# A change to a kernel

A Trainium2 kernel in raw Bass. Each change is traced through the code before it is run; then its result is given, and at the end why.

## The inputs

From the reference program:

~~~python
kernel_name = 'mk_early_fusion_embed_d2_tok_img1024_r4_9e9d65'
~~~

The reference program's inputs, by name, type and shape:

~~~text
x: float32 [32, 3, 128, 128]
x_txt: int32 [32, 128]
L0_tok_W: float32 [768, 256]
L0_tok_b: float32 [256]
L0_txt_weight: float32 [50257, 256]
L0_attn_wq: float32 [256, 256]
L0_attn_wk: float32 [256, 256]
L0_attn_wv: float32 [256, 256]
L0_ffn_w_up: float32 [1024, 256]
L0_ffn_w_down: float32 [256, 1024]
L1_attn_omega: float32 [1, 1, 512]
L1_attn_Win: float32 [1024, 256]
L1_attn_Wl: float32 [512, 512]
L1_attn_bl: float32 [512]
L1_attn_Wv: float32 [512, 512]
L1_attn_bv: float32 [512]
L1_attn_Wout: float32 [256, 512]
L1_ffn_router_indices: int32 [512, 2]
L1_ffn_routing_weights: float32 [512, 8]
L1_ffn_gate_up_proj: float32 [8, 256, 512]
L1_ffn_gate_up_proj_bias: float32 [8, 512]
L1_ffn_down_proj: float32 [8, 256, 256]
L1_ffn_down_proj_bias: float32 [8, 256]
~~~

## The kernel

This version passes the check below. Parts that the changes do not touch are left out, as marked.

~~~python
from contextlib import ExitStack
import concourse.bass as bass
from concourse import mybir
ALU = mybir.AluOpType
ACT = mybir.ActivationFunctionType
F32 = mybir.dt.float32
F32R = mybir.dt.float32r
I32 = mybir.dt.int32
U32 = mybir.dt.uint32
AX_X = mybir.AxisListType.X
P = 128
NB = 32
D = 256
DC = D // P
N_IMG = 64
N_TXT = 128
T = N_IMG + N_TXT
KP = 3 * 16 * 16
KPC = KP // P
FF = 1024
FC = FF // P
G = NB // 2
TILES = 3
GT = TILES * P
DI = 512
IC = DI // P
# ... lines 27 to 31 left out
MT = 512
LIMIT = 7.0
ALPHA = 1.702
def wait(eng, sem, count):
    if isinstance(count, int) and count <= 0:
        return
    eng.wait_ge(sem, count)
# ... lines 39 to 43 left out
def part_a(nc, W, io, consts):
    with ExitStack() as ctx:
        def sb(name, shape, dt=F32):
            return ctx.enter_context(nc.sbuf_tensor(name, shape, dt))
        def sem(name):
            return ctx.enter_context(nc.semaphore(name))
        stage = sb("weight_stage", [P, 4 * DI])
# ... lines 51 to 54 left out
        tok_h, tok_l = sb("tokW_hi", [P, KPC, D], F32R), sb("tokW_lo", [P, KPC, D], F32R)
        qk_h, qk_l = sb("qk_hi", [P, DC, D], F32R), sb("qk_lo", [P, DC, D], F32R)
        wv_h, wv_l = sb("wv_hi", [P, DC, D], F32R), sb("wv_lo", [P, DC, D], F32R)
        up_w = sb("ternary_up", [P, DC, FF], F32R)
        dn_w = sb("ternary_down", [P, FC, D], F32R)
        mask = sb("causal_mask", [P, TILES, D])
        patches = sb("patches", [P, KPC, P])
        pat_h, pat_l = sb("patches_hi", [P, KPC, P], F32R), sb("patches_lo", [P, KPC, P], F32R)
        emb = sb("embedded", [P, 2, TILES, D])
        stats, moments = sb("ln_stats", [P, TILES, 6]), sb("ln_moments", [P, TILES, 2])
        ve, rstd = sb("ln_var_eps", [P, TILES]), sb("ln_rstd", [P, TILES])
        xn = sb("x_normed", [P, TILES, D])
        xT_h, xT_l = sb("xT_hi", [P, DC, GT], F32R), sb("xT_lo", [P, DC, GT], F32R)
        tT_h, tT_l = sb("tT_hi", [P, DC, GT], F32R), sb("tT_lo", [P, DC, GT], F32R)
        v_h, v_l = sb("v_hi", [P, TILES, D], F32R), sb("v_lo", [P, TILES, D], F32R)
        prob = sb("probs", [P, TILES, D])
# ... lines 71 to 76 left out
        den2, scale2 = sb("ln2_den", [P, TILES]), sb("ln2_scale", [P, TILES])
# ... lines 78 to 83 left out
        act_h, act_l = sb("gelu_hi", [P, FC, GT], F32R), sb("gelu_lo", [P, FC, GT], F32R)
        flat_act = act[:].rearrange("p a b -> p (a b)")
# ... lines 86 to 97 stand in the diff
        XT = ps[:, 0:2, :]
        SC = ps[:, 2:4, :].rearrange("p a b -> p (a b)")
        VO = ps[:, 4:6, :].rearrange("p a b -> p (a b)")
        ident, ones, halfpow = consts.ident, consts.ones, consts.halfpow
        s = {}
        for name in """tern_in stage_in0 stage_in1 ids_in0 ids_in1 w_hi w_lo w_abs_parts w_abs w_alpha w_alpha_ps w_sum w_sign const_in mask_zero mask_ready
                merge_ps qk_in qk_ready
                patch_in patch_hi patch_lo tok_done emb_img text_in0 text_in1 ln_stats ln_aggr ln_ve ln_rstd ln_out xT_done
                x_hi x_lo t_done t_hi t_lo v_done v_hi v_lo score_done max_done negmax_done exp_done pT_done pT_hi
# ... lines 107 to 119 stand in the diff
                chunks.append((src[:, a:b], flat(hi)[:, a:b], flat(lo)[:, a:b], b - a))
# ... lines 121 to 132 stand in the diff
            def step(g, sl, half):
                if prepare is not None and isinstance(g, int):
                    prepare(g)
                for kind, k in order:
                    off = offset.get(kind, 1)
                    if not isinstance(g, int) or 0 <= g + off < G:
# ... lines 139 to 141 left out
            with eng.Fori(1, G // 2 - 2) as half_:
                step(2 * half_, 0, half_)
# ... lines 144 to 154 stand in the diff
                n, k = n - 1, k + FC
            if isinstance(n, int) and n < 0:
                return
            if k in lo_vector:
                eng.wait_ge(s["ffn_lo_v"], len(lo_vector) * n + lo_vector.index(k) + 1)
# ... lines 160 to 166 left out
        def _(sp):
            def prepare(g):
                if g == -4:
                    sp.dma_start(vec[:], io["vectors"]).then_inc(s["vec_in"], 16)
                if g == 1:
                    sp.wait_ge(s["c8"], 1)
# ... lines 173 to 196 stand in the diff
                    sp.dma_start(wk, io["wk"]).then_inc(s["qk_in"], 16)
                    sp.dma_start(bias_tok[:], io["tokb"]).then_inc(s["const_in"], 16)
                for n in tern_of.get(g, ()):
                    sp.wait_ge(s["w_lo"], 3)
                    wait(sp, s["w_sum"], 2 * n)
                    sp.dma_start(stage[:], tern[n][0]).then_inc(s["tern_in"], 16)
            def piece(kind, k, n, sl, half):
                if kind == "patch_load":
                    wait(sp, s["patch_lo"], n)
                    wait(sp, s["patch_hi"], n)
                    sp.dma_start(patches[:], io["patches"][n]).then_inc(s["patch_in"], 16)
                if kind == "ids_load":
                    wait(sp, text_in[sl], 32 * half)
                    sp.dma_start(ids[:, sl, :], io["ids"][n]).then_inc(ids_in[sl], 16)
                if kind == "h2" and k == TILES - 1:
                    sp.wait_ge(s["h2_done"], TILES * (n + 1))
                    for j in range(2):
                        sp.dma_start(io["h2"][2 * n + j, 0:N_IMG, :],
                                     h[j * N_IMG:(j + 1) * N_IMG, sl, 0, :]).then_inc(s["stored"], 16)
# ... lines 216 to 221 stand in the diff
            nc.gpsimd.memset(mask[:], 0.0).then_inc(s["mask_zero"], 1)
            pool.wait_ge(s["mask_zero"], 1)
            nc.gpsimd.affine_select(out=mask[:, 0, :], in_=mask[:, 0, :], compare_op=ALU.is_ge, fill=MASKED,
                                    base=0, pattern=[[-1, D]], channel_multiplier=1).then_inc(s["mask_zero"], 1)
            pool.wait_ge(s["mask_zero"], 2)
            nc.gpsimd.affine_select(out=mask[:, 0, 0:N_IMG], in_=mask[:, 0, 0:N_IMG], compare_op=ALU.is_ge,
# ... lines 228 to 234 left out
            def piece(kind, k, n, sl, half):
                if kind == "gather":
                    pool.wait_ge(ids_in[sl], 16 * (half + 1))
                    wait(pool, s["h1_done"], n - 1)
# ... lines 239 to 263 left out
                if kind == "root2":
# ... lines 265 to 267 left out
                    nc.gpsimd.tensor_scalar(pair[:, 1, :], moments2[:, :, 1], LN_EPS, None,
                                            ALU.add).then_inc(s["ln2_pair"], 1)
                    pool.wait_ge(s["ln2_pair"], n + 1)
                    nc.gpsimd.tensor_tensor(roots[:], pair[:], halfpow[:, 0:1, 0:TILES].to_broadcast([P, 2, TILES]),
                                            ALU.pow).then_inc(s["ln2_roots"], 1)
            run(pool, piece)
# ... lines 274 to 280 stand in the diff
                    nc.scalar.activation(soft[:, 3, :], soft[:, 2, :], ACT.Ln).then_inc(s["c4"], 1)
                for n in chunks_of.get(g, ()):
                    _, hi_, _, cols = chunks[n]
                    sc.wait_ge(stage_in[n % 2], 16 * (n // 2 + 1))
                    nc.scalar.activation(hi_, stage_half[n % 2][:, 0:cols], ACT.Copy).then_inc(s["w_hi"], 1)
# ... lines 286 to 289 left out
            def hi(out, in_, done, got, freed, n):
                sc.wait_ge(got, n + 1)
                wait(sc, freed, n)
                nc.scalar.activation(out, in_, ACT.Copy).then_inc(done, 1)
# ... lines 294 to 303 left out
            def piece(kind, k, n, sl, half):
                if kind == "gelu":
# ... lines 306 to 310 left out
                    if k:
# ... lines 312 to 327 stand in the diff
                if kind == "exp":
                    sc.wait_ge(s["negmax_done"], n + 1)
                    wait(sc, s["rinv_done"], n)
                    for i in range(TILES):
                        last = nc.scalar.activation(prob[:, i, :], prob[:, i, :], ACT.Exp, bias=negmax[:, i:i + 1],
# ... lines 333 to 350 left out
        def _(v):
            def ternary(n):
# ... lines 353 to 373 left out
            def softplus():
# ... lines 375 to 379 left out
                nc.vector.tensor_scalar(soft[:, 2, :], soft[:, 1, :], 1.0, None, ALU.add).then_inc(s["c3"], 1)
                v.wait_ge(s["c3"], 1)
                v.wait_ge(s["c4"], 1)
                nc.vector.tensor_scalar(soft[:, 4, :], soft[:, 2, :], -1.0, None, ALU.add).then_inc(s["c5"], 1)
                v.wait_ge(s["c5"], 1)
                nc.vector.tensor_scalar(soft[:, 5, :], soft[:, 4, :], 0.0, None, ALU.is_equal).then_inc(s["c5"], 1)
                v.wait_ge(s["c5"], 2)
                nc.vector.tensor_tensor(soft[:, 4, :], soft[:, 4, :], soft[:, 5, :], ALU.add).then_inc(s["c5"], 1)
                nc.vector.tensor_tensor(soft[:, 3, :], soft[:, 3, :], soft[:, 5, :], ALU.add).then_inc(s["c5"], 1)
                v.wait_ge(s["c5"], 4)
                nc.vector.reciprocal(soft[:, 6, :], soft[:, 4, :]).then_inc(s["c6"], 1)
                nc.vector.tensor_tensor(soft[:, 2, :], soft[:, 1, :], soft[:, 3, :], ALU.mult).then_inc(s["c6"], 1)
                v.wait_ge(s["c6"], 2)
                nc.vector.tensor_tensor(soft[:, 0, :], soft[:, 2, :], soft[:, 6, :], ALU.mult).then_inc(s["c7"], 1)
                v.wait_ge(s["c7"], 1)
                nc.vector.scalar_tensor_tensor(out=soft[:, 1, :], in0=omega, scalar=0.0, in1=soft[:, 0, :], op0=ALU.max,
                                               op1=ALU.add).then_inc(s["c7"], 1)
# ... lines 397 to 403 stand in the diff
                    v.wait_ge(s["w_hi"], n + 1)
                    nc.vector.tensor_tensor(lo_, stage_half[n % 2][:, 0:cols], hi_.bitcast(F32),
                                            ALU.subtract).then_inc(s["w_lo"], 1)
                if g == -3:
                    v.wait_ge(s["qk_ready"], 1)
                    nc.vector.scalar_tensor_tensor(out=qk_l[:], in0=SC[:, 0:DC * D].rearrange("p (a b) -> p a b", a=DC),
                                                   scalar=float(D) ** -0.5, in1=qk_h[:].bitcast(F32), op0=ALU.mult,
                                                   op1=ALU.subtract).then_inc(s["qk_ready"], 1)
                    v.wait_ge(s["const_in"], 16)
                    v.wait_ge(s["mask_ready"], 1)
            def lo(out, in_, hi_, got, done, n):
                v.wait_ge(got, n + 1)
                nc.vector.tensor_tensor(out, in_, hi_, ALU.subtract).then_inc(done, 1)
            def piece(kind, k, n, sl, half):
# ... lines 418 to 427 left out
                if kind == "add":
# ... lines 429 to 431 left out
                    nc.vector.tensor_tensor(sqsum[:], sqsum[:], sq[:, k % DEEP, :], ALU.add).then_inc(s["sqsum_done"], 1)
# ... lines 433 to 441 left out
                if kind == "pT_split":
                    lo(pT_l[:], ps[:, 0:2, :].rearrange("p a b -> p (a b)")[:, 0:5 * P]
                       .rearrange("p (a b) -> p a b", a=5), pT_h[:].bitcast(F32), s["pT_hi"], s["pT_lo"], n)
                    nc.vector.reciprocal(rinv[:], rowsum[:]).then_inc(s["rinv_done"], 1)
                if kind == "patch_split":
                    v.wait_ge(s["patch_in"], 16 * (n + 1))
                    wait(v, s["tok_done"], n)
# ... lines 449 to 459 stand in the diff
                    settle(v)
                    for i in range(TILES):
                        last = nc.vector.tensor_tensor_reduce(prob[:, i, :], SC[:, i * D:(i + 1) * D], mask[:, i, :],
                                                              1.0, MASKED, ALU.add, ALU.max, rowmax[:, i:i + 1])
                    last.then_inc(s["max_done"], 1)
                    v.wait_ge(s["max_done"], n + 1)
                    nc.vector.tensor_scalar(negmax[:], rowmax[:], -1.0, None, ALU.mult).then_inc(s["negmax_done"], 1)
                if kind == "emb":
                    v.wait_ge(s["tok_done"], n + 1)
                    wait(v, s["h1_done"], n - 1)
                    nc.vector.tensor_tensor(emb[:, sl, 0, :], ps[:, 2, 0:D], bias_tok[:], ALU.add).then_inc(s["emb_img"], 1)
# ... lines 471 to 535 left out
        def _(pe):
# ... lines 537 to 550 left out
            def turn(x, done):
                for i in range(TILES):
                    for c in range(DC):
                        last = nc.tensor.transpose(XT[:, c, i * P:(i + 1) * P], x[:, i, c * P:(c + 1) * P], ident[:])
                last.then_inc(done, 1)
            def keys(x, k, i):
                if i < 2:
# ... lines 558 to 583 stand in the diff
                                     stop=True).then_inc(s["w_alpha_ps"], 1)
                if kind == "up":
                    if k < 2:
                        wait(pe, s["h2_done"], TILES * n - 1 + k)
                        pe.wait_ge(s["x2_lo"], n + 1)
                        if isinstance(n, int) and n == 0 and k == 0:
                            pe.wait_ge(s["w_sum"], 4)
# ... lines 591 to 668 left out
                if kind == "pv":
                    pe.wait_ge(s["pT_lo"], n + 1)
                    pe.wait_ge(s["v_lo"], n + 1)
                    terms = (((0, 0),), ((1, 0), (2, 1)), ((3, 0), (4, 2)))
# ... lines 673 to 683 left out
def part_b(nc, W, io, consts):
    TT = T // 4
    R_RES, R_RING = 12, 4
    SQRT_HALF = 0.5 ** 0.5
    with ExitStack() as ctx:
# ... lines 689 to 694 stand in the diff
        minus = sb("B_minus_same_batch", [P, P])
        first = sb("B_not_first_step", [P, 1])
# ... lines 697 to 700 left out
        xn = sb("B_normed", [P, 2, D])
# ... lines 702 to 706 left out
        stage = sb("B_stage", [P, 2, 4, DI])
# ... lines 708 to 710 left out
        hs = sb("B_states", [P, 2, 4, P])
        y = sb("B_y", [P, 2, 4, P])
# ... lines 713 to 718 stand in the diff
        def state(j, k):
            return ps[:, STATE + j % 2, k * P:(k + 1) * P]
        def previous(j, k):
            return state(j, k - 1) if k else state(j - 1, 3)
# ... lines 723 to 729 stand in the diff
        res_in = [ctx.enter_context(nc.semaphore("B_res_in%d" % q)) for q in range(8)]
        arrived = [ctx.enter_context(nc.semaphore("B_arrived%d" % q)) for q in range(4)]
# ... lines 732 to 753 left out
        def _(sp):
# ... lines 755 to 763 left out
            for i in range(FIRST, LAST):
                if has(i - 2):
# ... lines 766 to 768 left out
                    sp.dma_start(io["out"][:, 4 * j:4 * j + 4, :], res[:, j % R_RES, :]).then_inc(stored[j % 4], 16)
                if has(i + 9):
                    load(i + 9)
                if has(i + 2):
# ... lines 773 to 777 left out
                    for g in range(IC):
                        sp.dma_start(ring[g * NB:(g + 1) * NB, j % R_RING].rearrange("b r w c -> b (r w c)"),
                                     stage[:, j % 2, :, g * P:(g + 1) * P]).then_inc(arrived[j % 4], 16)
            for j in range(TT - 4, TT):
# ... lines 782 to 787 stand in the diff
                nc.gpsimd.affine_select(out=minus[:], in_=minus[:], compare_op=ALU.not_equal, fill=-1.0, base=apart,
                                        pattern=[[-1, P]], channel_multiplier=1).then_inc(s["minus_zero"], 1)
# ... lines 790 to 818 left out
                    nc.gpsimd.tensor_tensor(shift[:, j % 2:j % 2 + 1], nmean[:], rstd[:, j % 2:j % 2 + 1],
                                            ALU.mult).then_inc(s["shift"], 1)
# ... lines 821 to 832 stand in the diff
                    sc.wait_ge(s["z"], j + 1)
                    wait(sc, s["gate"], j)
                    nc.scalar.activation(th_z[:], ps[:, bank("z", j), :], ACT.Tanh, scale=0.5).then_inc(s["tanh_z"], 1)
# ... lines 836 to 841 stand in the diff
                    sc.wait_ge(s["scan"], decayed(4 * j + 4) if j + 1 < TT else stepped(4 * j + 3))
                    wait(sc, s["y"], j - 1)
                    nc.scalar.activation(hs[:, j % 2].rearrange("p a b -> p (a b)"), ps[:, STATE + j % 2, :],
                                         ACT.Copy).then_inc(s["hs"], 1)
# ... lines 846 to 850 left out
                if has(i + 4):
                    j = i + 4
                    wait(sc, s["xT"], j - 1)
# ... lines 854 to 863 left out
                if has(i - 1):
# ... lines 865 to 867 left out
                    nc.scalar.activation(y_h[:, j % 2].rearrange("p a b -> p (a b)"), ps[:, TURN, :],
                                         ACT.Copy).then_inc(s["y_hi"], 1)
                if has(i + 4):
                    j = i + 4
# ... lines 872 to 877 stand in the diff
                    sc.wait_ge(s["rs"], j + 1)
                    nc.scalar.activation(stage[:, j % 2, U, :], ps[:, bank("v", j), :], ACT.Copy,
                                         scale=rs[:, j % 2:j % 2 + 1]).then_inc(s["u"], 1)
                    sc.wait_ge(s["log_decay"], j + 1)
                    nc.scalar.activation(stage[:, j % 2, LAM, :], u2[:], ACT.Exp).then_inc(s["lam"], 1)
                    if has(j + 1):
                        prefill_l(j + 1)
        @block.vector
        def _(v):
# ... lines 887 to 894 stand in the diff
                    wait_arrived(v, j)
                    wait(v, s["hs"], j - 1)
                wait(v, s["scan"], stepped(t - 1) if t else 0)
                nc.vector.tensor_tensor_reduce(prod[:], ring[:, j % R_RING, k, U, :], previous(j, k), 1.0, 0.0, ALU.mult,
                                               ALU.add, part[:, t % 2:t % 2 + 1]).then_inc(s["scan"], 1)
# ... lines 900 to 902 left out
                nc.vector.tensor_tensor(state(j, k), state(j, k), ring[:, j % R_RING, k, DRIVE, :],
                                        ALU.subtract).then_inc(s["scan"], 1)
            def step(i, k):
# ... lines 906 to 912 left out
                nc.vector.scalar_tensor_tensor(out=state(i, k), in0=lu[:, i % 2, k, :], scalar=dot[:, t % 2:t % 2 + 1],
                                               in1=state(i, k), op0=ALU.mult, op1=ALU.add).then_inc(s["scan"], 1)
# ... lines 915 to 920 stand in the diff
                if has(i - 2):
                    j = i - 2
                    v.wait_ge(s["wout"], j + 1)
                    nc.vector.scalar_tensor_tensor(out=res[:, j % R_RES, :], in0=ps[:, OUT, 0:D], scalar=0.5,
                                                   in1=res[:, j % R_RES, :], op0=ALU.mult,
                                                   op1=ALU.add).then_inc(s["res"], 1)
# ... lines 927 to 933 left out
                if has(i + 3):
                    j = i + 3
                    if j == 0:
                        v.wait_ge(s["rows_in"], 16)
# ... lines 938 to 950 left out
                if has(i - 1):
                    j = i - 1
                    v.wait_ge(s["y_hi"], j + 1)
                    nc.vector.tensor_tensor(y_l[:, j % 2].rearrange("p a b -> p (a b)"), ps[:, TURN, :],
                                            y_h[:, j % 2].rearrange("p a b -> p (a b)").bitcast(F32),
                                            ALU.subtract).then_inc(s["y_lo"], 1)
                if has(i + 4):
                    j = i + 4
# ... lines 959 to 964 stand in the diff
                    v.wait_ge(s["lam"], j + 1)
                    if j == 0:
                        nc.vector.tensor_scalar(stage[:, 0, LAM, :], stage[:, 0, LAM, :], first[:], None,
                                                ALU.mult).then_inc(s["first_ready"], 1)
                        v.wait_ge(s["first_ready"], 2)
                    v.wait_ge(s["xi"], j + 1)
                    nc.vector.scalar_tensor_tensor(out=stage[:, j % 2, DRIVE, :], in0=stage[:, j % 2, LAM, :], scalar=1.0,
                                                   in1=ps[:, bank("xi", j), :], op0=ALU.subtract,
# ... lines 973 to 981 stand in the diff
                for n, (a, b) in enumerate(terms):
                    last = nc.tensor.matmul(out, a, b, start=(not biased and ks[0] == 0 and n == 0),
                                            stop=(ks[-1] == DC - 1 and n == len(terms) - 1),
                                            skip_group_check=biased)
                return last
            def step(i, k):
# ... lines 988 to 993 stand in the diff
            for i in range(FIRST, LAST):
                step(i, 0)
                if has(i + 3):
# ... lines 997 to 1008 stand in the diff
                    wait(pe, s["res"], min(i - 1, TT))
# ... lines 1010 to 1015 stand in the diff
                    pe.wait_ge(s["y"], j + 1)
                    for r in range(4):
                        last = nc.tensor.transpose(ps[:, TURN, :].rearrange("p (a r) -> p r a", r=4)[:, r, :],
                                                   y[:, j % 2, r, :], ident[:])
                    last.then_inc(s["yT"], 1)
                step(i, 2)
# ... lines 1022 to 1042 stand in the diff
def part_c(nc, io, consts):
    MQ = MT // P
    SLOTS = 4
    with ExitStack() as ctx:
        def sb(name, shape, dt=F32):
            return ctx.enter_context(nc.sbuf_tensor(name, shape, dt))
        ident, halfpow = consts.ident, consts.halfpow
        acc, xn = sb("C_residual", [P, MQ, D]), sb("C_normed", [P, MQ, D])
# ... lines 1051 to 1059 left out
        raw = sb("C_raw", [P, 2, 6 * D])
        w_h, w_l = sb("C_w_hi", [P, SLOTS, 6 * D], F32R), sb("C_w_lo", [P, SLOTS, 6 * D], F32R)
        gate, up, th, glu = (sb("C_" + x, [P, 2, MT]) for x in ("gate", "up", "tanh", "glu"))
        a_h, a_l = sb("C_act_hi", [P, 2, 2, MT], F32R), sb("C_act_lo", [P, 2, 2, MT], F32R)
        ps = ctx.enter_context(nc.psum_tensor("psC", [P, 8, 512], F32))
# ... lines 1065 to 1073 left out
        raw_in = [s["raw_in0"], s["raw_in1"]]
# ... lines 1075 to 1090 left out
        def _(pool):
            def split(e):
                pool.wait_ge(s["w_hi"], e + 1)
                nc.gpsimd.tensor_tensor(w_l[:, e % SLOTS, :], raw[:, e % 2, :], w_h[:, e % SLOTS, :].bitcast(F32),
                                        ALU.subtract).then_inc(s["w_lo"], 1)
# ... lines 1096 to 1108 left out
        def _(sc):
            def split(e):
                sc.wait_ge(raw_in[e % 2], 16 * (e // 2 + 1))
                if e >= SLOTS:
                    sc.wait_ge(s["down"], MQ * (e - SLOTS + 1))
                nc.scalar.activation(w_h[:, e % SLOTS, :], raw[:, e % 2, :], ACT.Copy).then_inc(s["w_hi"], 1)
# ... lines 1115 to 1207 left out
        def _(pe):
            def product(out, lh, ll, rh, rl):
                terms = [t for k in range(DC) for t in ((lh(k), rh(k)), (lh(k), rl(k)), (ll(k), rh(k)))]
# ... lines 1211 to 1231 left out
            def down(e):
# ... lines 1233 to 1253 left out
            down(E_N - 1)
def program(nc, io):
    with ExitStack() as ctx:
        consts, W = Names(), Names()
        def sb(name, shape, dt=F32):
# ... lines 1259 to 1268 stand in the diff
        with nc.Block() as block:
            @block.gpsimd
            def _(pool):
                nc.gpsimd.memset(consts.ident[:], 0.0).then_inc(zeroed, 1)
# ... lines 1273 to 1282 left out
def kernel(x, x_txt, L0_tok_W, L0_tok_b, L0_txt_weight, L0_attn_wq, L0_attn_wk, L0_attn_wv, L0_ffn_w_up,
# ... lines 1284 to 1316 left out
    io, ins = {}, {}
    for name, a in arrays.items():
        a = np.ascontiguousarray(np.asarray(a))
        ins[f"in_{name}"] = a
        io[name] = nc.dram_tensor(f"in_{name}", a.shape, mybir.dt.from_np(a.dtype), kind="ExternalInput").ap()
    io["wq"] = io["wq"].rearrange("p (k n) -> p k n", k=DC)
    io["wk"] = io["wk"].rearrange("p (k n) -> p k n", k=DC)
    io["h2"] = nc.dram_tensor("layer0_out", (NB, T, D), F32, kind="Internal").ap()
    io["out"] = nc.dram_tensor("out_dram", (NB, T, D), F32, kind="ExternalOutput").ap()
# ... lines 1326 to 1328 left out
~~~

## The check

Each version is built for the chip and then run in the instruction-level simulator with its race detector on. The run must end, and the outputs must be finite and agree with the reference within bounds. A version can fail by a data race, a semaphore race, a deadlock, NaN or inf, wrong values, a read of memory that it has not written, or a refusal by the build. The simulator fills memory that was never written with NaN and refuses most reads of bytes that still belong to an earlier tile.

## Change 1, to the kernel above

~~~diff
--- before.py
+++ after.py
@@ -86,12 +86,6 @@
         wq, wk = (flat_act[:, i * DC * D:(i + 1) * DC * D].rearrange("p (a b) -> p a b", a=DC) for i in range(2))
         tern_tmp = sq[:].rearrange("p a b -> p (a b)")[:, 0:1024]
         vec, soft = sb("channel_vectors", [P, 3, IC]), sb("softplus", [P, 7, IC])
-        raw_l = stage[:].rearrange("p (a b) -> p a b", a=IC)
-        flat = lambda t: t[:].rearrange("p a b -> p (a b)")
-        raw_in = [flat(patches)[:, 0:DI], flat(mask)[:, 0:DI]]
-        flat_emb = emb[:].rearrange("p a b c -> p (a b c)")
-        raw_v = [flat(xn)[:, 0:DI]] + [flat_emb[:, m * DI:(m + 1) * DI] for m in range(3)]
-        nat = [flat(prob)[:, m * D:(m + 1) * D] for m in range(3)] + [flat(xn)[:, DI:DI + D]]
         ms, rms = sb("rms_mean", [P, TILES]), sb("rms_root", [P, TILES])
         rden, rscale = sb("rms_den", [P, TILES]), sb("rms_scale", [P, TILES])
         ps = ctx.enter_context(nc.psum_tensor("psA", [P, 8, 512], F32))
@@ -107,13 +101,12 @@
                 pT_lo pv_done rinv_done h1_done ln2_stats ln2_aggr ln2_pair ln2_roots ln2_den ln2_scale ln2_out
                 x2T_done x2_hi x2_lo up_done gelu_done sq_done ffn_hi ffn_lo ffn_lo_v sqsum_done ss_done ms_done rms_done
                 warmed rden_done rscale_done down_done h2_done stored
-                vec_in c1 c2 c3 c4 c5 c6 c7 c8 rows_out raw_l_in raw_in raw_v_in nat_ps nat_ready m_ps m_hi m_lo""".split():
+                vec_in c1 c2 c3 c4 c5 c6 c7 c8 rows_out raw_in""".split():
             s[name] = sem("A_" + name)
         def flat(t):
             return t[:].rearrange("p a b -> p (a b)")
         chunks = []
-        for src, hi, lo in ((io["tokW"], tok_h, tok_l), (io["wvT"], wv_h, wv_l), (io["WinT"], W.in_h, W.in_l),
-                            (io["WoutT"], W.out_h, W.out_l)):
+        for src, hi, lo in ((io["tokW"], tok_h, tok_l), (io["wvT"], wv_h, wv_l)):
             cols = flat(hi).shape[1]
             for a in range(0, cols, 1024):
                 b = min(cols, a + 1024)
@@ -121,12 +114,12 @@
         tern = [(io["upT"], 0, flat(up_w)), (io["downT"], 1, flat(dn_w))]
         block = ctx.enter_context(nc.Block())
         order = """ids_load exp tok ternary.0 up.0 up.1 pT patch_split patch_load emb pT_split root1 gelu.0 v v_split
-                merge.0 gelu.1 up.2 up.3 gelu.2 add.1 apply1 pv merged.0 up.4 gelu.3 add.2 merge.1 xT gelu.4 up.5 x_split ternary.1
-                gelu.5 merged.1 up.6 add.3 up.7 merge.2 gelu.6 gelu.7 merged.2 exp_table t h1 root2 gather t_split add.4 add.5
-                merge.3 down.0 down.1 merged.3 score scale2 add.6 add.7 x2T ss merge.4 down.2 max x2_split merged.4 rscale
+                gelu.1 up.2 up.3 gelu.2 add.1 apply1 pv up.4 gelu.3 add.2 xT gelu.4 up.5 x_split ternary.1
+                gelu.5 up.6 add.3 up.7 gelu.6 gelu.7 exp_table t h1 root2 gather t_split add.4 add.5
+                down.0 down.1 score scale2 add.6 add.7 x2T ss down.2 max x2_split rscale
                 h2.0 h2.1 h2.2""".split()
         order = [(w.split(".")[0], int((w + ".0").split(".")[1])) for w in order]
-        offset = {"merge": 0, "merged": 0, "up": 0, "gelu": 0, "add": 0, "down": 0, "ss": 0, "rscale": 0, "h2": 0, "tok": 2, "emb": 2, "root1": 2, "apply1": 2,
+        offset = {"up": 0, "gelu": 0, "add": 0, "down": 0, "ss": 0, "rscale": 0, "h2": 0, "tok": 2, "emb": 2, "root1": 2, "apply1": 2,
                   "xT": 2, "x_split": 2, "t": 2, "t_split": 2, "score": 2, "max": 2, "ternary": 2, "patch_load": 4, "ids_load": 3,
                   "patch_split": 3, "gather": 3}
         def run(eng, piece, prepare=None):
@@ -144,11 +137,11 @@
                 step(2 * half_ + 1, 1, half_)
             for g in range(G - 4, G):
                 step(g, g % 2, g // 2)
-        chunks_of = {-3: (0, 1, 2), 0: (3, 4), 1: (5,)}
+        chunks_of = {-3: (0, 1, 2)}
         tern_of = {-2: (0, 1)}
         def existing(n):
             return min(n + 1, G) if isinstance(n, int) else n + 1
-        lo_vector = (3, 5, 7)
+        lo_vector = ()
         lo_pool = [k for k in range(FC) if k not in lo_vector]
         def wait_lo(eng, n, k):
             if k < 0:
@@ -173,24 +166,12 @@
                     sp.dma_start(W.rows[0].rearrange("(k m p) -> p k m", p=P, k=3), vec[:],
                                  allow_slow_non_contiguous=True).then_inc(s["rows_out"], 16)
                 if g == G - 4:
-                    sp.wait_ge(s["w_lo"], len(chunks))
-                    sp.dma_start(stage[:], io["WlT"]).then_inc(s["raw_l_in"], 16)
-                if g == G - 2:
-                    sp.wait_ge(s["patch_lo"], G)
-                    sp.wait_ge(s["max_done"], G)
-                    sp.wait_ge(s["xT_done"], G)
-                    for c in range(DC):
-                        sp.dma_start(raw_in[c], io["WinT"][:, 2 * DI * c:2 * DI * c + DI]).then_inc(s["raw_in"], 16)
-                    sp.dma_start(raw_v[0], io["WvT"][:, 0:DI]).then_inc(s["raw_v_in"], 16)
-                if g == G - 1:
-                    sp.wait_ge(s["h1_done"], G)
-                    sp.dma_start(flat_emb, io["WvT"][:, DI:4 * DI]).then_inc(s["raw_v_in"], 16)
+                    for a, b in ((W.raw_in, io["WinT"]), (W.raw_l, io["WlT"]), (W.raw_v, io["WvT"]), (W.raw_out, io["WoutT"])):
+                        sp.dma_start(a[:].rearrange("p a b -> p (a b)"), b).then_inc(s["raw_in"], 16)
                 for n in chunks_of.get(g, ()):
                     src, _, _, cols = chunks[n]
                     if n >= 2:
                         sp.wait_ge(s["w_lo"], n - 1)
-                    if n in (3, 4):
-                        sp.wait_ge(s["w_sum"], 4)
                     sp.dma_start(stage_half[n % 2][:, 0:cols], src).then_inc(stage_in[n % 2], 16)
                 if g == -3:
                     sp.dma_start(wq, io["wq"]).then_inc(s["qk_in"], 16)
@@ -216,6 +197,7 @@
                         sp.dma_start(io["h2"][2 * n + j, N_IMG:T, :], h[:, sl, 1 + j, :]).then_inc(s["stored"], 16)
             run(sp, piece, prepare)
             sp.wait_ge(s["rows_out"], 16)
+            sp.wait_ge(s["raw_in"], 64)
             sp.wait_ge(s["stored"], 64 * G)
         @block.gpsimd
         def _(pool):
@@ -274,7 +256,7 @@
         @block.scalar
         def _(sc):
             def prepare(g):
-                if g == -1:
+                if g == -2:
                     sc.wait_ge(s["c1"], 1)
                     nc.scalar.activation(soft[:, 1, :], soft[:, 0, :], ACT.Exp, scale=-1.0).then_inc(s["c2"], 1)
                     sc.wait_ge(s["c3"], 1)
@@ -312,16 +294,6 @@
                         square(n, k - 1)
                     if k == FC - 1:
                         square(n, k)
-                if kind == "merged" and isinstance(n, int) and n == G - 1:
-                    if k == 0:
-                        sc.wait_ge(s["nat_ps"], 1)
-                        nc.scalar.activation(flat(prob)[:, 0:DI], ps[:, 2, :], ACT.Copy)
-                        nc.scalar.activation(nat[2], ps[:, 3, 0:D], ACT.Copy)
-                        nc.scalar.activation(nat[3], ps[:, 3, D:2 * D], ACT.Copy).then_inc(s["nat_ready"], 1)
-                    else:
-                        hi_ = (W.l_h, W.v_h)[(k - 1) // 2]
-                        sc.wait_ge(s["m_ps"], k)
-                        nc.scalar.activation(hi_[:, (k - 1) % 2, :], ps[:, 2 + (k - 1) % 2, :], ACT.Copy).then_inc(s["m_hi"], 1)
                 if kind == "exp_table":
                     wait(sc, s["warmed"], n)
                     nc.scalar.activation(warm[:], ones[:, 0:1], ACT.Exp).then_inc(s["warmed"], 1)
@@ -397,7 +369,7 @@
                 v.wait_ge(s["c7"], 2)
                 nc.vector.tensor_scalar(vec[:, 0, :], soft[:, 1, :], -C_DECAY / 2, None, ALU.mult).then_inc(s["c8"], 1)
             def prepare(g):
-                if g == -1:
+                if g == -2:
                     softplus()
                 for n in chunks_of.get(g, ()):
                     _, hi_, lo_, cols = chunks[n]
@@ -449,11 +421,6 @@
                     nc.vector.tensor_copy(pat_h[:], patches[:]).then_inc(s["patch_hi"], 1)
                 if kind == "ternary" and isinstance(n, int) and n == 0:
                     ternary(k)
-                if kind == "merged" and isinstance(n, int) and n == G - 1 and k:
-                    hi_, lo_ = ((W.l_h, W.l_l), (W.v_h, W.v_l))[(k - 1) // 2]
-                    v.wait_ge(s["m_hi"], k)
-                    nc.vector.tensor_tensor(lo_[:, (k - 1) % 2, :], ps[:, 2 + (k - 1) % 2, :],
-                                            hi_[:, (k - 1) % 2, :].bitcast(F32), ALU.subtract).then_inc(s["m_lo"], 1)
                 if kind == "max":
                     v.wait_ge(s["score_done"], n + 1)
                     wait(v, s["pT_done"], n)
@@ -558,26 +525,6 @@
                     return x[:, k, 0:2 * P]
                 return x[:, k, :].rearrange("p (t c) -> p t c", t=TILES)[:, 0:3:2, :]
             def piece(kind, k, n, sl, half):
-                if kind == "merge" and isinstance(n, int) and n == G - 1:
-                    if k == 0:
-                        pe.wait_ge(s["raw_l_in"], 16)
-                        pe.wait_ge(s["raw_in"], 32)
-                        pe.wait_ge(s["max_done"], G)
-                        for m in range(IC):
-                            for c in range(DC):
-                                last = nc.tensor.transpose(ps[:, 2 + m // 2, (m % 2) * D + c * P:(m % 2) * D + (c + 1) * P],
-                                                           raw_in[c][:, m * P:(m + 1) * P], ident[:])
-                        last.then_inc(s["nat_ps"], 1)
-                    else:
-                        c = (k - 1) % 2
-                        pe.wait_ge(s["nat_ready"], 1)
-                        wait(pe, s["m_lo"], k - 2)
-                        if k == 3:
-                            pe.wait_ge(s["raw_v_in"], 32)
-                        for m in range(IC):
-                            last = nc.tensor.matmul(ps[:, 2 + c, :], nat[m][:, c * P:(c + 1) * P],
-                                                    raw_l[:, m, :] if k < 3 else raw_v[m], start=(m == 0), stop=(m == IC - 1))
-                        last.then_inc(s["m_ps"], 1)
                 if kind == "ternary" and isinstance(n, int) and n == 0:
                     pe.wait_ge(s["w_abs"], k + 1)
                     nc.tensor.matmul(ps[:, 7, k:k + 1], ones[:], absum[:, k:k + 1], start=True,
@@ -689,6 +636,11 @@
         def sb(name, shape, dt=F32):
             return ctx.enter_context(nc.sbuf_tensor(name, shape, dt))
         ident, ones, halfpow = consts.ident, consts.ones, consts.halfpow
+        nat = sb("B_Win_rows", [P, IC, D])
+        in_h, in_l = sb("Win_hi", [P, DC, 2 * DI], F32R), sb("Win_lo", [P, DC, 2 * DI], F32R)
+        l_h, l_l = sb("Wl_Win_hi", [P, DC, DI], F32R), sb("Wl_Win_lo", [P, DC, DI], F32R)
+        v_h, v_l = sb("Wv_Win_hi", [P, DC, DI], F32R), sb("Wv_Win_lo", [P, DC, DI], F32R)
+        out_h, out_l = sb("Wout_hi", [P, IC, D], F32R), sb("Wout_lo", [P, IC, D], F32R)
         rows = sb("B_channel_rows", [P, 3, DI])
         sp_row, l_row, v_row = (rows[:, k, :] for k in range(3))
         warm = sb("B_table_warm", [P, 1])
@@ -713,6 +665,7 @@
         y_h, y_l = sb("B_y_hi", [P, 2, IC, P], F32R), sb("B_y_lo", [P, 2, IC, P], F32R)
         ps = ctx.enter_context(nc.psum_tensor("psB", [P, 8, 512], F32))
         U, LAM, DRIVE, GATE = range(4)
+        MERGE = (0, 1, 2, 3)
         TURN, OUT, STATE, DOT = 3, 4, 5, 7
         def bank(what, j):
             return (4 * j + "l v xi z".split().index(what)) % 3
@@ -723,7 +676,7 @@
         XT = ps[:, OUT, D:2 * D].rearrange("p (c t) -> p c t", c=DC)
         dot = ps[:, DOT, :]
         s = {}
-        for name in """rows_in swept minus_zero first_ready first_sum h_zero bias_l bias_v
+        for name in """rows_in nat_ps nat_ready m_ps m_hi m_lo w_hi w_lo minus_zero first_ready first_sum h_zero bias_l bias_v
                 stats aggr ve rstd shift applied xT x_hi x_lo l v xi z tanh_l log_decay lam vsq rs u drive
                 tanh_z gate lu scan dot hs y yT y_hi y_lo wout res""".split():
             s[name] = ctx.enter_context(nc.semaphore("B_" + name))
@@ -782,6 +735,10 @@
                 wait_stored(sp, j)
         @block.gpsimd
         def _(pool):
+            for n, (lo, hi, raw) in enumerate(((in_l[:, 0], in_h[:, 0], W.raw_in[:, 0]), (in_l[:, 1], in_h[:, 1], W.raw_in[:, 1]),
+                                               (out_l[:], out_h[:], W.raw_out[:]))):
+                pool.wait_ge(s["w_hi"], n + 1)
+                nc.gpsimd.tensor_tensor(lo, raw, hi.bitcast(F32), ALU.subtract).then_inc(s["w_lo"], 1)
             nc.gpsimd.memset(minus[:], 0.0).then_inc(s["minus_zero"], 1)
             for n, apart in enumerate(range(-96, 97, 32)):
                 pool.wait_ge(s["minus_zero"], n + 1)
@@ -821,12 +778,20 @@
         @block.scalar
         def _(sc):
             nc.scalar.activation(warm[:], ones[:, 0:1], ACT.Tanh)
+            for h in range(2):
+                sc.wait_ge(s["nat_ps"], h + 1)
+                nc.scalar.activation(nat[:, 2 * h:2 * h + 2, :].rearrange("p a b -> p (a b)"), ps[:, STATE + h, :],
+                                     ACT.Copy).then_inc(s["nat_ready"], 1)
+            for hi, raw in ((in_h[:, 0], W.raw_in[:, 0]), (in_h[:, 1], W.raw_in[:, 1]), (out_h[:], W.raw_out[:])):
+                nc.scalar.activation(hi, raw, ACT.Copy).then_inc(s["w_hi"], 1)
+            def merged(n):
+                sc.wait_ge(s["m_ps"], n + 1)
+                nc.scalar.activation((l_h, v_h)[n // 2][:, n % 2, :], ps[:, MERGE[n], :], ACT.Copy).then_inc(s["m_hi"], 1)
+            merged(0)
+            merged(1)
             def prefill_l(j):
                 wait(sc, s["u"], j)
                 nc.scalar.activation(ps[:, bank("l", j), :], l_row, ACT.Copy).then_inc(s["bias_l"], 1)
-            sc.wait_ge(s["swept"], 2)
-            sc.wait_ge(s["rows_in"], 16)
-            prefill_l(0)
             for i in range(FIRST, LAST):
                 if has(i + 2):
                     j = i + 2
@@ -836,6 +801,8 @@
                 if has(i + 3):
                     j = i + 3
                     wait(sc, s["drive"], j)
+                    if j == 0:
+                        sc.wait_ge(s["m_lo"], 2)
                     nc.scalar.activation(ps[:, bank("v", j), :], v_row, ACT.Copy).then_inc(s["bias_v"], 1)
                 if has(i - 1):
                     j = i - 1
@@ -872,6 +839,12 @@
                     wait(sc, s["z"], j - 1)
                     sc.wait_ge(s["xT"], j + 1)
                     nc.scalar.activation(x_h[:, j % 2], XT, ACT.Copy).then_inc(s["x_hi"], 1)
+                if i == -4:
+                    merged(2)
+                    sc.wait_ge(s["rows_in"], 16)
+                    sc.wait_ge(s["m_lo"], 1)
+                    prefill_l(0)
+                    merged(3)
                 if has(i + 3):
                     j = i + 3
                     wait_arrived(sc, j - 2)
@@ -887,8 +860,14 @@
             nc.vector.tensor_reduce(first[:], ident[:, 0:P:4], AX_X, ALU.add).then_inc(s["first_sum"], 1)
             v.wait_ge(s["first_sum"], 1)
             nc.vector.tensor_scalar(first[:], first[:], -1.0, 1.0, ALU.mult, ALU.add).then_inc(s["first_ready"], 1)
+            v.wait_ge(s["nat_ready"], 2)
             nc.vector.memset(state(-1, 3), 0.0).then_inc(s["h_zero"], 1)
             v.wait_ge(s["h_zero"], 1)
+            def merged(n):
+                hi, lo = ((l_h, l_l), (v_h, v_l))[n // 2]
+                v.wait_ge(s["m_hi"], n + 1)
+                nc.vector.tensor_tensor(lo[:, n % 2, :], ps[:, MERGE[n], :], hi[:, n % 2, :].bitcast(F32),
+                                        ALU.subtract).then_inc(s["m_lo"], 1)
             def ahead(t):
                 j, k = t // 4, t % 4
                 if k == 0:
@@ -915,6 +894,9 @@
                 if t + 1 < T:
                     ahead(t + 1)
             for i in range(FIRST, LAST):
+                if i == -4:
+                    merged(0)
+                    merged(1)
                 if i == 0:
                     ahead(0)
                 step(i, 0)
@@ -959,6 +941,9 @@
                     v.wait_ge(s["x_hi"], j + 1)
                     nc.vector.tensor_tensor(x_l[:, j % 2], XT, x_h[:, j % 2].bitcast(F32),
                                             ALU.subtract).then_inc(s["x_lo"], 1)
+                if i == -4:
+                    merged(2)
+                    merged(3)
                 step(i, 3)
                 if has(i + 3):
                     j = i + 3
@@ -973,9 +958,20 @@
                                                    op1=ALU.mult).then_inc(s["drive"], 1)
         @block.tensor
         def _(pe):
-            for b in range(2):
-                nc.tensor.matmul(ps[:, b, :], W.l_h[:, 0, 0:P], W.l_h[:, 0, :], start=True, stop=True).then_inc(s["swept"], 1)
-            pe.wait_ge(s["minus_zero"], 8)
+            for m in range(IC):
+                for c in range(DC):
+                    last = nc.tensor.transpose(ps[:, STATE + m // 2, (m % 2) * D + c * P:(m % 2) * D + (c + 1) * P],
+                                               W.raw_in[:, c, m * P:(m + 1) * P], ident[:])
+                if m % 2:
+                    last.then_inc(s["nat_ps"], 1)
+            pe.wait_ge(s["nat_ready"], 2)
+            def merge(n):
+                for m in range(IC):
+                    last = nc.tensor.matmul(ps[:, MERGE[n], :], nat[:, m, (n % 2) * P:(n % 2 + 1) * P],
+                                            (W.raw_l, W.raw_v)[n // 2][:, m, :], start=(m == 0), stop=(m == IC - 1))
+                last.then_inc(s["m_ps"], 1)
+            merge(0)
+            merge(1)
             def project(out, j, hi, lo, biased=False, ks=range(DC)):
                 terms = [t for c in ks for t in ((x_h[:, j % 2, c, :], hi[:, c, :]), (x_h[:, j % 2, c, :], lo[:, c, :]),
                                                  (x_l[:, j % 2, c, :], hi[:, c, :]))]
@@ -988,6 +984,8 @@
                 if not has(i):
                     return
                 t = 4 * i + k
+                if t == 0:
+                    pe.wait_ge(s["minus_zero"], 8)
                 pe.wait_ge(s["scan"], products(t))
                 nc.tensor.matmul(dot[:, t % 2:t % 2 + 1], minus[:], part[:, t % 2:t % 2 + 1], start=True,
                                  stop=True).then_inc(s["dot"], 1)
@@ -997,12 +995,14 @@
                     j = i + 3
                     pe.wait_ge(s["x_lo"], j + 1)
                     pe.wait_ge(s["bias_l"], j + 1)
-                    project(ps[:, bank("l", j), :], j, W.l_h, W.l_l, biased=True).then_inc(s["l"], 1)
+                    project(ps[:, bank("l", j), :], j, l_h, l_l, biased=True).then_inc(s["l"], 1)
                 step(i, 1)
                 if has(i + 3):
                     j = i + 3
+                    if j == 0:
+                        pe.wait_ge(s["m_lo"], 4)
                     pe.wait_ge(s["bias_v"], j + 1)
-                    project(ps[:, bank("v", j), :], j, W.v_h, W.v_l, biased=True).then_inc(s["v"], 1)
+                    project(ps[:, bank("v", j), :], j, v_h, v_l, biased=True).then_inc(s["v"], 1)
                 if has(i + 4):
                     j = i + 4
                     pe.wait_ge(s["applied"], j + 1)
@@ -1010,6 +1010,10 @@
                     for c in range(DC):
                         last = nc.tensor.transpose(XT[:, c, :], xn[:, j % 2, c * P:(c + 1) * P], ident[:])
                     last.then_inc(s["xT"], 1)
+                if i == -4:
+                    merge(2)
+                    merge(3)
+                    pe.wait_ge(s["m_lo"], 2)
                 if has(i - 1):
                     j = i - 1
                     wait(pe, s["y_lo"], j)
@@ -1022,21 +1026,25 @@
                 if has(i + 3):
                     j = i + 3
                     wait(pe, s["gate"], j)
-                    project(ps[:, bank("xi", j), :], j, W.in_h[:, :, 0:DI], W.in_l[:, :, 0:DI]).then_inc(s["xi"], 1)
+                    if j == 0:
+                        pe.wait_ge(s["w_lo"], 2)
+                    project(ps[:, bank("xi", j), :], j, in_h[:, :, 0:DI], in_l[:, :, 0:DI]).then_inc(s["xi"], 1)
                     pe.wait_ge(s["log_decay"], j + 1)
-                    project(ps[:, bank("z", j), :], j, W.in_h[:, :, DI:2 * DI], W.in_l[:, :, DI:2 * DI], ks=range(1))
+                    project(ps[:, bank("z", j), :], j, in_h[:, :, DI:2 * DI], in_l[:, :, DI:2 * DI], ks=range(1))
                 step(i, 3)
                 if has(i + 3):
                     j = i + 3
-                    project(ps[:, bank("z", j), :], j, W.in_h[:, :, DI:2 * DI], W.in_l[:, :, DI:2 * DI],
+                    project(ps[:, bank("z", j), :], j, in_h[:, :, DI:2 * DI], in_l[:, :, DI:2 * DI],
                             ks=range(1, DC)).then_inc(s["z"], 1)
                 if has(i - 1):
                     j = i - 1
+                    if j == 0:
+                        pe.wait_ge(s["w_lo"], 3)
                     pe.wait_ge(s["y_lo"], j + 1)
                     wait(pe, s["x_lo"], min(i + 5, TT))
-                    terms = [t for g in range(IC) for t in ((y_h[:, j % 2, g, :], W.out_h[:, g, :]),
-                                                            (y_h[:, j % 2, g, :], W.out_l[:, g, :]),
-                                                            (y_l[:, j % 2, g, :], W.out_h[:, g, :]))]
+                    terms = [t for g in range(IC) for t in ((y_h[:, j % 2, g, :], out_h[:, g, :]),
+                                                            (y_h[:, j % 2, g, :], out_l[:, g, :]),
+                                                            (y_l[:, j % 2, g, :], out_h[:, g, :]))]
                     for n, (a, b) in enumerate(terms):
                         last = nc.tensor.matmul(ps[:, OUT, 0:D], a, b, start=(n == 0), stop=(n == len(terms) - 1))
                     last.then_inc(s["wout"], 1)
@@ -1259,10 +1267,8 @@
             return ctx.enter_context(nc.sbuf_tensor(name, shape, dt))
         consts.ident, consts.ones = sb("ident", [P, P]), sb("ones", [P, P])
         consts.halfpow = sb("half_powers", [P, 2, 4])
-        W.in_h, W.in_l = sb("Win_hi", [P, DC, 2 * DI], F32R), sb("Win_lo", [P, DC, 2 * DI], F32R)
-        W.l_h, W.l_l = sb("Wl_Win_hi", [P, DC, DI], F32R), sb("Wl_Win_lo", [P, DC, DI], F32R)
-        W.v_h, W.v_l = sb("Wv_Win_hi", [P, DC, DI], F32R), sb("Wv_Win_lo", [P, DC, DI], F32R)
-        W.out_h, W.out_l = sb("Wout_hi", [P, IC, D], F32R), sb("Wout_lo", [P, IC, D], F32R)
+        W.raw_in, W.raw_out = sb("raw_Win", [P, DC, 2 * DI]), sb("raw_Wout", [P, IC, D])
+        W.raw_l, W.raw_v = sb("raw_Wl", [P, IC, DI]), sb("raw_Wv", [P, IC, DI])
         W.rows = nc.dram_tensor("channel_rows", (1, 3 * DI), F32, kind="Internal").ap()
         zeroed = ctx.enter_context(nc.semaphore("ident_zeroed"))
         made = ctx.enter_context(nc.semaphore("consts_made"))
~~~

### Trace

1. Hunks in order.
   - Part A: the aliases `raw_l`, `raw_in`, `raw_v`, `nat` and the first `flat` go; semaphores `raw_l_in raw_v_in nat_ps nat_ready m_ps m_hi m_lo` go, `raw_in` stays.
   - `chunks` keeps only tokW and wvT; `order` and `offset` lose merge/merged; `chunks_of` keeps -3; `lo_vector` becomes `()`.
   - SP loads four raw weights at g = G-4 and waits `raw_in` 64 at the end. Softplus moves from g = -1 to g = -2 on ACT and VectorE. The merge pieces of PE, ACT and VectorE go.
   - Part B: new `nat` and hi/lo weights, `MERGE = (0, 1, 2, 3)`, new semaphores; Pool splits; ACT copies and `merged`; VectorE `merged`; PE transposes and `merge`; `swept` goes; the `minus_zero` wait moves to t = 0; `prefill_l(0)` moves to i = -4; projections use local weights.
   - program: hi/lo weights are replaced by `raw_in, raw_out, raw_l, raw_v`.

2. Chunks. tokW has 6*256 = 1536 columns, so chunks 0 and 1; wvT has 512, so chunk 2. `chunks_of = {-3: (0, 1, 2)}` covers exactly these, and the `w_lo` 3 wait before the ternary loads is met by three splits. The removed `w_sum` guard concerned only chunks 3 and 4.

3. Raw loads. At g = 12, four DMAs add 16 each: 64, and `sp.wait_ge(s["raw_in"], 64)` takes the full total, so no partial count is trusted. Shapes: WinT 2048 columns into [2, 1024]; WlT and WvT 2048 into [4, 512]; WoutT 1024 into [4, 256]. The destinations are allocated in program and alias nothing in part A, so the dropped waits `patch_lo`, `max_done`, `xT_done`, `h1_done` protected only aliases that no longer exist.

4. Does the removed `flat` lambda leave a gap? `def flat(t)` stands before the `chunks` loop, its first printed use. The lines between use no `flat`.

5. `lo_vector = ()`. `lo_pool` becomes 0..7, and `if k in lo_vector` is never true, so `.index` is not reached. The pool branch of `wait_lo` and the Pool and VectorE low-part code are left out. The printed selection derives both sets from one tuple; the verdict takes nothing else from unseen lines.

6. Softplus. VectorE and ACT both move to -2, so c1 to c7 still pair. `vec_in` is issued at g = -4 and c8 is wanted at g = 1. SP's ternary loads at -2 wait `w_lo` 3, produced at -3 on VectorE, before softplus. ACT's split copies at -3 also come before its softplus. No cycle.

7. Part B start, PE. Eight transposes write banks 5 and 6: m = 0,1 at offsets 0..511 of bank 5, then `nat_ps` 1; m = 2,3 in bank 6, then 2. ACT reads bank 5 after 1 and bank 6 after 2, while PE writes only the other bank. The skill's PSUM page makes a shared bank and quadrant a collision; none occurs. `nat[:, 2 * h:2 * h + 2, :]` is 512 wide, matching the layout.
   VectorE clears `state(-1, 3)`, bank 5 + 1 = 6, columns 384..511. Could it meet ACT's read? `v.wait_ge(s["nat_ready"], 2)` precedes it.

8. merge(0), merge(1): PE waits `nat_ready` 2, then writes all 512 columns of banks 0 and 1, four fp32 matmuls each, start on m = 0 only. ACT `merged(0)` waits `m_ps` 1 and reads bank 0; VectorE waits `m_hi` 1 and reads bank 0 afterwards. The same pattern gives bank 1. While VectorE reads bank 0, ACT may read bank 1, which is a different bank.

9. Trip i = -4. VectorE takes merged(0) and merged(1) first, so `m_lo` becomes 2. Tile 0 is normalised; PE waits `applied` 1, writes XT in bank 4, then merge(2) to bank 2, merge(3) to bank 3, then waits `m_lo` 2. ACT makes `x_h`, then merged(2) on `m_ps` 3, then `rows_in` 16, `m_lo` 1, prefill bank 0, merged(3). VectorE makes `x_l` from `x_hi` 1, then merged(2) and merged(3) on `m_hi` 3 and 4.
   Cycle test: ACT needs only `m_lo` 1, already given at the top of VectorE's trip; VectorE's `m_hi` 4 needs PE `m_ps` 4, which precedes PE's own wait. Closed. Should earlier trips exist, ACT's first two merges precede its loop and need no VectorE value.

10. Overwriting bank 0 by the prefill: the readers were ACT itself and VectorE's merged(0). `sc.wait_ge(s["m_lo"], 1)` follows VectorE's read, which itself followed ACT's `m_hi` 1.

11. Trip i = -3, j = 0: banks l = 0, v = 1, xi = 2, z = 0. The v prefill waits `m_lo` 2, so bank 1 is free. PE waits `x_lo` 1 and `bias_l` 1, reads `l_h, l_l` (covered by `m_lo` 2), waits `m_lo` 4 before `v_h, v_l`, and `w_lo` 2 before `in_h, in_l`. xi into bank 2 comes after `m_lo` 4, beyond both reads of merged(2). Bank 3 (TURN) first returns at i = 1, after the same wait.

12. Does dropping `swept` break the biased products? They use `start=False` over ACT-written bias, and the skill's PSUM page says ACT writes do not set the bits, so a clear bit would discard the bias. merge(0) and merge(1) start once and write every column and all 128 partitions of banks 0 and 1, leaving the bits set. For j = 1, l uses bank 1 and v bank 2; bank 1 was written by merge(1) and v0, bank 2 by merge(2) and xi0. The bias survives.

13. Pool splits. w_hi 1, 2, 3 come from ACT's three copies before its merges; the waits n + 1 match. All operands are SBUF, so the ban on PSUM for Pool is kept. `out_h, out_l` wait `w_lo` 3 at j = 0. `minus`: one memset plus 7 selects (-96..96 by 32) gives 8, and PE waits 8 at t = 0, before the first use of `minus`. Nothing ahead of it needs that wait.

14. Algebra. nat[m] columns c*P.. hold the transpose of the first 512 columns of Win's chunk c; the product with raw_l or raw_v summed over four m equals the old one. n // 2 picks l or v, n % 2 picks c, in PE, ACT and VectorE alike.

15. Space. Old shared weights 40960 bytes; new raws 28672. Part A and part C shrink by 12288. Part B grows by 28672 + 40960 + 4096 - 40960 = 32768. Its full total is not formable because declarations are left out; those counted here (ring about 32 KiB, stage 16, res 12, weights 72) leave wide room under about 208 KiB.

16. Weighing. No printed line gives a fault. The riskiest access is the bias prefill into bank 0 over merged data with the accumulate bits relied upon; `sc.wait_ge(s["m_lo"], 1)` and the full-bank merge matmul close it. Residual risk lies in the unseen low-part code and part B's total space. The forecast is a pass.

Verdict before the run: it passes the check (chance of passing: 88 in 100).

### Result

The version passed the check. It also gave the right result on a Trainium2 chip.

## Why change 1 passed

A near version failed with a data race:

~~~text
PsumBankConflict: PSUM bank conflict (core 0): DVE WRITE(psB) and the earlier PE WRITE(psB) both use PSUM bank 6, partitions 0-31, and nothing orders them: the earlier instruction is PE instruction #2910 and engine DVE is only synchronized with PE instructions through #2902.
Prior Instruction I-9848 :  PE Matmult out=[dt.float32@psB_set+3456:[[4096, 128], [1, 128]]] in=[dt.float32@ident_set:[[128, 128], [1, 128]], dt.float32@raw_Win_set+1408:[[2048, 128], [1, 128]]] start_tensor_calc=True stop_tensor_calc=True is_transpose=True tile_size=(128, 128) tile_position=(0, 0)  update:S[B_nat_ps]++1
[cut]
~~~

From that version to this one (the hunks that bear on the fault; 10 others are left out):

~~~diff
--- before.py
+++ after.py
@@ -859,4 +861,5 @@
             v.wait_ge(s["first_sum"], 1)
             nc.vector.tensor_scalar(first[:], first[:], -1.0, 1.0, ALU.mult, ALU.add).then_inc(s["first_ready"], 1)
+            v.wait_ge(s["nat_ready"], 2)
             nc.vector.memset(state(-1, 3), 0.0).then_inc(s["h_zero"], 1)
             v.wait_ge(s["h_zero"], 1)
~~~

The easiest place to break is the start of part B, where two engines write bank 6. PE transposes the m = 2 and m = 3 blocks into `ps[:, STATE + m // 2, ...]`, which is bank 6. VectorE clears `state(-1, 3)`, and since -1 % 2 is 1 this is bank 6, columns 384 to 511. The version orders them with `v.wait_ge(s["nat_ready"], 2)` before the memset. The second `nat_ready` comes from ACT's copy of bank 6, which itself waited for `nat_ps` 2, so PE's last write and ACT's read are both over.

The near version lacks that wait. Its message names the pair's PE side: output offset 3456 = 6*512 + 384 and input offset 1408 = 1024 + 384, so m = 3, c = 1, the eighth transpose (#2910; VectorE was synchronized only through #2902, and 2910 - 2902 = 8). The VectorE write is likely the memset, the only early VectorE write to bank 6; the cut message does not print it.

The deciding rule, that engines must be ordered per bank and 32-partition quadrant, is in the Trainium skill's PSUM page and in the message. The ten other differing hunks are not printed, so what they change cannot be checked here; the printed hunk alone orders this pair.

The trace in hindsight. The forecast was right. Step 7 decided it: it asked whether the memset could meet ACT's read and closed it with `nat_ready` 2. That wait also orders the memset after PE's write, the pair the near run reported, through ACT's wait on `nat_ps`. Steps 9 to 12 rightly close the reuse of banks 0 to 2 and the bias bits. Step 5 rested on left-out low-part code, step 9 on the unprinted `FIRST`, and step 15 on part B's unseen declarations, the ring's among them. The pass settles the doubts of steps 5 and 15: low-part split and space both hold. Step 16 ranked the prefill riskiest, while the run's evidence points at the memset. No chip run of the near version is shown.

To carry over. When set-up work borrows PSUM banks that another engine initialises, find each engine's first write to those banks and check that a wait orders it after the borrower's last write and the last read, per bank and quadrant.
